# A change to a kernel

A Trainium2 kernel in raw Bass for eight cores. Each change is traced through the code before it is run; then its result is given, and at the end why.

## The inputs

From the reference program:

~~~python
kernel_name = 'mk_seq_preln_d1_jaxref_1024_888129'
def setup_inputs(seed: int = 0):
    np.random.seed(seed)
    _w = jnp.asarray
    def _L0_attn_setup():
        import jax, jax.numpy as jnp
        import numpy as np
        B, N, DIM = (2, 4096, 1024)
        H, DH, F = (16, 64, 256)
        key = jax.random.key(seed)
        ks = jax.random.split(key, 12)
        s = 1.0 / np.sqrt(DIM)
        inp = {'x': jax.random.normal(ks[0], (B, N, DIM), jnp.float32), 'Wq': jax.random.normal(ks[1], (DIM, H * DH), jnp.float32) * s, 'bq': jax.random.normal(ks[2], (H * DH,), jnp.float32) * 0.02, 'Wk': jax.random.normal(ks[3], (DIM, H * DH), jnp.float32) * s, 'bk': jax.random.normal(ks[4], (H * DH,), jnp.float32) * 0.02, 'Wv': jax.random.normal(ks[5], (DIM, H * DH), jnp.float32) * s, 'bv': jax.random.normal(ks[6], (H * DH,), jnp.float32) * 0.02, 'Wproj': jax.random.normal(ks[7], (H * DH, DIM), jnp.float32) * s, 'bproj': jax.random.normal(ks[8], (DIM,), jnp.float32) * 0.02, 'wq_feat': jax.random.normal(ks[9], (DH, F), jnp.float32) / np.sqrt(DH), 'wk_feat': jax.random.normal(ks[10], (DH, F), jnp.float32) / np.sqrt(DH)}
        return inp
    _L0_attn_in = _L0_attn_setup()
    def _L0_ffn_setup():
        import jax, jax.numpy as jnp
        import numpy as np
        D_MODEL = 1024
        D_FF = 4096
        NUM_EXPERTS = 8
        B, N = (16, 1024)
        key = jax.random.key(seed)
        ks = jax.random.split(key, 7)
        s_in = 1.0 / np.sqrt(D_MODEL)
        s_ff = 1.0 / np.sqrt(D_FF)
        return {'x': jax.random.normal(ks[0], (B, N, D_MODEL), dtype=jnp.float32), 'Wr': jax.random.uniform(ks[1], (D_MODEL, NUM_EXPERTS), jnp.float32, -s_in, s_in), 'br': jax.random.uniform(ks[2], (NUM_EXPERTS,), jnp.float32, -s_in, s_in), 'W1': jax.random.uniform(ks[3], (NUM_EXPERTS, D_MODEL, D_FF), jnp.float32, -s_in, s_in), 'b1': jax.random.uniform(ks[4], (NUM_EXPERTS, D_FF), jnp.float32, -s_in, s_in), 'W2': jax.random.uniform(ks[5], (NUM_EXPERTS, D_FF, D_MODEL), jnp.float32, -s_ff, s_ff), 'b2': jax.random.uniform(ks[6], (NUM_EXPERTS, D_MODEL), jnp.float32, -s_ff, s_ff)}
    _L0_ffn_in = _L0_ffn_setup()
    _d = {
        "L0_attn_x": _L0_attn_in["x"],
        "L0_attn_Wq": _L0_attn_in["Wq"],
        "L0_attn_bq": _L0_attn_in["bq"],
        "L0_attn_Wk": _L0_attn_in["Wk"],
        "L0_attn_bk": _L0_attn_in["bk"],
        "L0_attn_Wv": _L0_attn_in["Wv"],
        "L0_attn_bv": _L0_attn_in["bv"],
        "L0_attn_Wproj": _L0_attn_in["Wproj"],
        "L0_attn_bproj": _L0_attn_in["bproj"],
        "L0_attn_wq_feat": _L0_attn_in["wq_feat"],
        "L0_attn_wk_feat": _L0_attn_in["wk_feat"],
        "L0_ffn_Wr": _L0_ffn_in["Wr"],
        "L0_ffn_br": _L0_ffn_in["br"],
        "L0_ffn_W1": _L0_ffn_in["W1"],
        "L0_ffn_b1": _L0_ffn_in["b1"],
        "L0_ffn_W2": _L0_ffn_in["W2"],
        "L0_ffn_b2": _L0_ffn_in["b2"],
    }
    _x0 = _d["L0_attn_x"]
    _d["L0_attn_x"] = jax.random.normal(jax.random.fold_in(jax.random.key(seed), 1), (8, 8192, 1024), dtype=_x0.dtype)
    del _x0
    return _d
~~~

## The kernel

This version passes the check below. Parts that the changes do not touch are left out, as marked.

~~~python
import contextlib
import numpy as np
import ml_dtypes
import concourse.bass as bass
import concourse.mybir as mybir
from concourse.bass_utils import run_bass_kernel_spmd
F32 = mybir.dt.float32
BF16 = mybir.dt.bfloat16
I32 = mybir.dt.int32
AF = mybir.ActivationFunctionType
ALU = mybir.AluOpType
AXX = mybir.AxisListType.X
N_CORES = 8
SEQ = 8192
D = 1024
H = 16
FD = 256
DFF = 4096
NEXP = 8
TG = 512
NG = SEQ // TG
NSUB = SEQ // 128
NU = 8 * NG
# ... lines 24 to 32 stand in the diff
SMALL0 = 16512
MAIN0 = 20352
MAIN_END = MAIN0 + 204 * KB
W1_BLOCKS = [(0, 1), (1, 3), (3, 6), (6, 12), (12, 20), (20, 32)]
W2_BLOCKS = [(0, 8), (8, 18), (18, 25), (25, 32)]
F1_ORDER = [(t, fc) for f0, f1e in W1_BLOCKS for t in range(3) for fc in range(f0, f1e)]
F1_ORDER += [(t, fc) for t in range(3, NCT) for fc in range(32)]
F1_POS = {tf: i for i, tf in enumerate(F1_ORDER)}
F1_DONE = [max(F1_POS[(t, fc)] for fc in range(32)) + 1 for t in range(NCT)]
def build_program():
    nc = bass.Bass("TRN2", target_bir_lowering=False)
    x_d = nc.dram_tensor("x", [SEQ, D], F32, kind="ExternalInput")
    wq_d = nc.dram_tensor("wq", [2, 128, 8, 512], F32, kind="ExternalInput")
    wk_d = nc.dram_tensor("wk", [2, 128, 8, 512], F32, kind="ExternalInput")
    wv_d = nc.dram_tensor("wv", [2, 128, 8, 512], F32, kind="ExternalInput")
    wp_d = nc.dram_tensor("wp", [2, 128, 8, 512], F32, kind="ExternalInput")
    bc_d = nc.dram_tensor("bcols", [128, 16], F32, kind="ExternalInput")
    bvr_d = nc.dram_tensor("bvrep", [128, D], F32, kind="ExternalInput")
    bpr_d = nc.dram_tensor("bprep", [128, D], F32, kind="ExternalInput")
    wqf_d = nc.dram_tensor("wqf", [128, FD], F32, kind="ExternalInput")
    wkf_d = nc.dram_tensor("wkf", [128, FD], F32, kind="ExternalInput")
    wr_d = nc.dram_tensor("wr", [128, 512], F32, kind="ExternalInput")
    rc_d = nc.dram_tensor("rconst", [128, 24], F32, kind="ExternalInput")
    w1_d = nc.dram_tensor("w1", [NEXP * 32, 128, D], F32, kind="ExternalInput")
    b1_d = nc.dram_tensor("b1", [NEXP * 128, 32], F32, kind="ExternalInput")
# ... lines 58 to 64 stand in the diff
    y_scr = nc.dram_tensor("yscr", [SEQ, D], BF16, kind="Internal")
    ctx = contextlib.ExitStack()
    def at(name, shape, dt, off):
        return nc.alloc_sbuf_tensor_at(name, shape, dt, offset=off)
    small_at = [SMALL0]
    def small(name, shape, dt):
        n = 4 * int(np.prod(shape[1:]))
        t = at(name, shape, dt, small_at[0])
        small_at[0] += (n + 31) // 32 * 32
        assert small_at[0] <= MAIN0
        return t
    def main(name, shape, dt, kb):
        return at(name, shape, dt, MAIN0 + int(kb * KB))
# ... lines 78 to 87 stand in the diff
    cand = small("cand", [128, 8], F32)
    cand2 = small("cand2", [128, 8], F32)
    smax = small("smax", [128, 1], F32)
    eseli = small("eseli", [128, 1], I32)
    b1selT = small("b1selT", [128, 32], F32)
    bcols = small("bcols_s", [128, 16], F32)
    bkc, bqc = bcols[:, 0:8], bcols[:, 8:16]
    warm = small("warm", [128, 1], F32)
    bst = small("bst", [128, 48], F32)
    mv = [small(f"mv{i}", [128, 8], F32) for i in range(2)]
    lnv = [small(f"lnv{i}", [128, 4], F32) for i in range(2)]
    rstd = [small(f"rstd{i}", [128, 4], F32) for i in range(2)]
    bsty = small("bsty", [128, 48], F32)
    mvy = small("mvy", [128, 8], F32)
    lnvy = small("lnvy", [128, 4], F32)
    rstdy = small("rstdy", [128, 4], F32)
    nmy = small("nmy", [128, 4], F32)
    nmry = small("nmry", [128, 4], F32)
    wk = main("wk_s", [128, 2, 8, 512], BF16, 0)
    wv = main("wv_s", [128, 2, 8, 512], BF16, 16)
    wq = main("wq_s", [128, 2, 8, 512], BF16, 32)
    wp = main("wp_s", [128, 2, 8, 512], BF16, 48)
    xnT = [main(f"xnT{i}", [128, 8, TG], BF16, 64 + 8 * i) for i in range(2)]
# ... lines 111 to 122 stand in the diff
    wr = main("wr_s", [128, 512], F32, 120)
    qp = [main(f"qp{i}", [128, 2048], BF16, 128.25 + 4 * i) for i in range(RING)]
    y = [main(f"y{i}", [128, D], BF16, 172.25 + 2 * i) for i in range(8)]
    b0 = 188.25
# ... lines 127 to 138 stand in the diff
    b2rep = main("b2rep", [128, D], F32, 88)
    w2a = main("w2a", [128, 18, D], BF16, 92)
    w2b = main("w2b", [128, 14, D], BF16, 176)
    w2 = [w2a[:, i, :] for i in range(18)] + [w2b[:, i, :] for i in range(14)]
    hb = [main(f"hb{i}", [128, 32, TC], BF16, 128 + 16 * i) for i in range(3)]
# ... lines 144 to 157 stand in the diff
    s_const = sem("s_const")
    s_wkf = sem("s_wkf")
    s_wqf = sem("s_wqf")
# ... lines 161 to 164 left out
    s_ms = sem("s_memset")
    s_d = sem("s_dve_chain")
    s_xa = [sem(f"s_xa{i}") for i in range(8)]
    s_va = sem("s_va")
    s_ln = sem("s_ln")
# ... lines 170 to 177 left out
    s_vmm = sem("s_vmm")
    s_vev = sem("s_vev")
    s_kf = sem("s_kf")
# ... lines 181 to 202 stand in the diff
    s_x1 = sem("s_x1")
    s_x1st = [sem(f"s_x1st{i}") for i in range(8)]
    s_vy = sem("s_vy")
    s_rstdy = sem("s_rstdy")
# ... lines 207 to 212 stand in the diff
    s_rdve = sem("s_router_dve")
    s_rpe = sem("s_router_pe")
    s_gb1 = sem("s_gb1")
# ... lines 216 to 219 left out
    s_x1c = [sem(f"s_x1c{i}") for i in range(3)]
    s_f1 = sem("s_f1")
    s_hev = sem("s_hev")
# ... lines 223 to 229 stand in the diff
        elif n < Y_ACT[0]:
            eng.wait_ge(s_yd, n + 1)
        else:
            eng.wait_ge(s_yd, n + 1 - len(Y_ACT))
    def sp_prog(sp):
# ... lines 235 to 239 left out
        def load_xn(g):
            sp.wait_ge(s_xst[g % 2], 16 * (NG // 2))
            if g < 2:
                sp.wait_ge(s_vmm, 8 * (NG - 1 + g))
            else:
                sp.wait_ge(s_qmm, 8 * (g - 1))
            sp.dma_start(out=xnT[g % 2][:, :, :], in_=xn_scr[g]).then_inc(s_xnl[g % 2], 16)
        sp.dma_start(out=eye[:, :], in_=eye_d[:, :]).then_inc(s_eye, 16)
        for n in range(4):
            load_xa(n)
        sp.dma_start(out=bcols[:, :], in_=bc_d[:, :]).then_inc(s_bc, 16)
        sp.wait_ge(s_wk[0], 16)
        sp.dma_start(out=bvrep[:, :], in_=bvr_d[:, :]).then_inc(s_bv, 16)
        for n in range(4, 8):
            load_xa(n)
        sp.wait_ge(s_wv[1], 16)
# ... lines 256 to 262 stand in the diff
                for s in range(4):
                    load_xa(4 * (g + 2) + s)
            if g < 2:
# ... lines 266 to 279 left out
        for u in range(NSLOT + 1):
            if u % 8 == 1 and 2 <= (u + 15) // 8 < NG:
                load_xn((u + 15) // 8)
# ... lines 283 to 295 stand in the diff
                sp.dma_start(out=x1_scr[n * 128:(n + 1) * 128, :], in_=xb[n % 8][:, :]
                             ).then_inc(s_x1st[n % 8], 16)
            w = u - LAG_P - 6
            if w >= 0 and w % 4 < 2 and w // 4 < NSUB // 2:
                n = 2 * (w // 4) + w % 4
                wait_y(sp, n)
# ... lines 302 to 314 stand in the diff
        for t in range(NCT):
            if t + 3 < NCT:
                sp.wait_ge(s_f1, F1_DONE[t])
                load_yt(sp, t + 3)
            for n in (2 * t, 2 * t + 1):
# ... lines 320 to 322 left out
                if n + 3 < NSUB:
                    sp.wait_ge(s_ost[n % 3], 16 * (n // 3 + 1))
                    load_x1(sp, n + 3)
        for i in range(3):
            sp.wait_ge(s_ost[i], 16 * len(range(i, NSUB, 3)))
    def load_yt(sp, t):
        for n in (2 * t, 2 * t + 1):
            sp.wait_ge(s_yst[n % 8], 16 * (n // 8 + 1))
        sp.dma_start_transpose(out=ytc[t % 3][:, :, :], in_=y_scr[t * TC:(t + 1) * TC, :]
                               ).then_inc(s_ytc[t % 3], 16)
    def load_x1(sp, n):
        sp.wait_ge(s_x1st[n % 8], 16 * (n // 8 + 1))
        sp.dma_start(out=x1c[n % 3][:, :], in_=x1_scr[n * 128:(n + 1) * 128, :]
                     ).then_inc(s_x1c[n % 3], 16)
    def act_prog(act):
# ... lines 338 to 351 left out
        def rstd_y(j):
            s = 2 * (j % 2)
            rstd_of(s_vy, 2 * (j + 1), mvy[:, 2 * s + 1:2 * s + 4:2], lnvy[:, s:s + 2],
                    rstdy[:, s:s + 2], s_rstdy)
        def apply_y(n):
            s = n % 4
            c = 2 * (n - Y_ACT[0])
            act.activation(nmy[:, s:s + 1], mvy[:, 2 * s:2 * s + 1], AF.Copy, bias=0.0,
                           scale=-1.0).then_inc(s_nmr, 1)
            act.wait_ge(s_rstdy, n // 2 + 1)
            act.wait_ge(s_nmr, c + 1)
# ... lines 363 to 388 stand in the diff
            act.activation(xnT[g][:, 4 * half:4 * half + 4, s * 128:(s + 1) * 128],
                           PTb[n % 4][:, 0:512].rearrange("p (c t) -> p c t", t=128),
                           AF.Copy).then_inc(s_tev, 1)
        def k_ev(g, p):
            act.wait_ge(s_kmm, 8 * g + p + 1)
            act.activation(kT[:, p, :], PKV[p % 2] if g == 0 else PK[:, :], AF.Identity, bias=bkc[:, p:p + 1], scale=1.0
                           ).then_inc(s_kev, 1)
        def k_exp(g, p):
            n = 8 * g + p
            for par in range(2):
                act.wait_ge(s_kf, 2 * n + par + 1)
                if par == 0 and n >= 2:
                    act.wait_ge(s_ctx, n - 1)
# ... lines 402 to 408 stand in the diff
            if fc == 0 and u >= RING:
                act.wait_ge(s_n, u - RING + 1)
            act.activation(qp[u % RING][:, fc * 1024:(fc + 1) * 1024], PF[fc][:, :], AF.Exp
                           ).then_inc(s_qexp, 1)
        act.wait_ge(s_ms, 1)
# ... lines 414 to 427 left out
        for g in range(NG):
            for p in range(8):
# ... lines 430 to 432 left out
                if g + 1 < NG:
                    k_ev(g + 1, p)
                elif p >= 1:
                    if p == 1:
                        act.wait_ge(s_const, 16 * N_CONST)
                    q_ev(p - 1)
                if p == 4 and g + 3 < NG:
                    rstd_a(g + 3)
        for u in range(NSLOT + 1):
            if u + LAG_Q < NU:
                q_ev(u + LAG_Q)
# ... lines 444 to 453 stand in the diff
                for n in (w // 2, w // 2 + 1):
                    if n in Y_ACT:
                        apply_y(n)
        act.wait_ge(s_gb1, 16)
        for n, (t, fc) in enumerate(F1_ORDER):
            act.wait_ge(s_f1, n + 1)
            act.activation(hb[t % 3][:, fc, :], P1[n % 4], AF.Relu, bias=b1selT[:, fc:fc + 1],
                           scale=1.0).then_inc(s_hev, 1)
    def dve_prog(dve):
        n_d = [0]
        def mark(ins):
            n_d[0] += 1
            ins.then_inc(s_d, 1)
            return n_d[0]
        def stats_a(g, s):
# ... lines 469 to 472 left out
            c = mark(dve.bn_stats(bst[:, b + 6:b + 12], xa[n % 8][:, 512:1024]))
            dve.wait_ge(s_d, c)
# ... lines 475 to 477 left out
        def apply_a(g, s):
# ... lines 479 to 481 left out
            elif s == 0:
                dve.wait_ge(s_rstd, g + 4)
            if g in (2, 3):
                dve.wait_ge(s_tp, 8 * (g - 2) + 2 * s + 2)
            elif g >= 4 and s == 0:
                dve.wait_ge(s_xtr[g % 2], 64 * (g // 2 - 1))
# ... lines 488 to 500 stand in the diff
                dve.wait_ge(s_bv, 16)
            dve.wait_ge(s_vmm, 8 * g + p + 1)
            dve.tensor_tensor(v[g % 2][:, s, half * 8:half * 8 + 8, 0:64],
                              (PKV[p % 2] if g == 0 else PV[:, :])
# ... lines 505 to 547 stand in the diff
            b = 12 * s
            dve.wait_ge(s_x1, w + 1)
            c = mark(dve.bn_stats(bsty[:, b + 6 * half:b + 6 * half + 6],
                                  xb[n % 8][:, half * 512:half * 512 + 512]))
            if half == 1:
                dve.wait_ge(s_d, c)
                dve.bn_aggr(mvy[:, 2 * s:2 * s + 2],
                            bsty[:, b:b + 12].rearrange("p (a b) -> p a b", b=6)
                            ).then_inc(s_vy, 1)
        def apply_y(n):
# ... lines 558 to 573 stand in the diff
            apply_a(0, s - 1)
        apply_a(0, 3)
# ... lines 576 to 583 left out
        for g in range(NG):
            for p in range(8):
                if p > 0:
                    c_acc(g, p - 1)
                elif g > 0:
                    c_acc(g - 1, 7)
                if g + 1 < NG:
# ... lines 591 to 593 left out
                if g + 3 < NG:
                    if p < 4:
# ... lines 596 to 630 stand in the diff
                          ).then_inc(s_rdve, 1)
        dve.wait_ge(s_rpe, 1)
        c = mark(dve.scalar_tensor_tensor(score[:, :], PK[:, 0:8], 1.0 / SEQ, rc[:, 0:8],
                                          ALU.mult, ALU.add))
        dve.wait_ge(s_d, c)
        c = mark(dve.reduce_max(smax[:, :], score[:, :], axis=AXX))
        dve.wait_ge(s_d, c)
        c = mark(dve.tensor_scalar(cand[:, :], score[:, :], smax[:, :], -8.0, ALU.is_ge,
                                   ALU.mult))
        dve.wait_ge(s_d, c)
        c = mark(dve.tensor_tensor(cand2[:, :], cand[:, :], rc[:, 8:16], ALU.add))
        dve.wait_ge(s_d, c)
        dve.tensor_reduce(eseli[:, :], cand2[:, :], AXX, ALU.min).then_inc(s_rdve, 1)
        dve.wait_ge(s_gb2, 16)
        for n in range(NSUB):
            xt = x1c[n % 3]
            dve.wait_ge(s_x1c[n % 3], 16 * (n // 3 + 1))
            c = mark(dve.tensor_tensor(xt[:, :], xt[:, :], b2rep[:, :], ALU.add))
            dve.wait_ge(s_d, c)
            for half in range(2):
                dve.wait_ge(s_f2, 2 * n + half + 1)
                dst = xt[:, half * 512:half * 512 + 512]
                dve.tensor_tensor(dst, P2[2 * (n % 2) + half], dst, ALU.add).then_inc(s_oc, 1)
    def pe_prog(pe):
        def t_a(g, p):
            n, s, half = 8 * g + p, p // 2, p % 2
            if half == 0:
# ... lines 658 to 660 left out
            for c in range(4):
                c0 = (4 * half + c) * 128
                i_t = pe.transpose(PTb[n % 4][:, c * 128:(c + 1) * 128],
                                   xn[g % 2][:, s, c0:c0 + 128], eye[:, :])
            i_t.then_inc(s_tp, 1)
        def k_proj(g, p):
            if p == 0 and g < 2:
                pe.wait_ge(s_tev, 8 * (g + 1))
            elif p == 0:
# ... lines 670 to 673 left out
            elif g == 1 and p == 0:
                pe.wait_ge(s_vev, 8)
# ... lines 676 to 679 left out
            for dc in range(8):
                i_k = pe.matmul(PKV[p % 2] if g == 0 else PK[:, :],
                                wk[:, p // 4, dc, (p % 4) * 128:(p % 4) * 128 + 128],
                                xnT[g % 2][:, dc, :], start=(dc == 0), stop=(dc == 7))
            i_k.then_inc(s_kmm, 1)
        def v_proj(g, p):
            s, half = p % 4, p // 4
            if g == 0 and s == 0:
                pe.wait_ge(s_wv[half], 16)
            if g == 0 and p < 2:
                pe.wait_ge(s_kev, 7 + p)
            elif g == 0:
                pe.wait_ge(s_vev, p - 1)
            else:
                pe.wait_ge(s_vev, 8 * g + p)
            for dc in range(8):
                i_v = pe.matmul(PKV[p % 2] if g == 0 else PV[:, :], xnT[g % 2][:, dc, s * 128:(s + 1) * 128],
                                wv[:, half, dc, :],
                                start=(dc == 0), stop=(dc == 7))
            i_v.then_inc(s_vmm, 1)
        def k_feat(g, p):
# ... lines 701 to 704 left out
            for s in range(4):
                for par in range(2):
                    i_f = pe.matmul(PF[par][:, s * 256:(s + 1) * 256],
                                    kT[64 * par:64 * par + 64, p, s * 128:(s + 1) * 128],
                                    wkf[64 * par:64 * par + 64, :], start=True, stop=True)
                    if s == 3:
                        i_f.then_inc(s_kf, 1)
        def k_ctx(g, p):
            n = 8 * g + p
            pe.wait_ge(s_kexp, 2 * n + 2)
            if p == 0:
# ... lines 716 to 755 stand in the diff
            pe.wait_ge(s_qev, u + 1)
            for fc in range(2):
                if u >= 1:
                    pe.wait_ge(s_qexp, 2 * u - 1 + fc)
                elif fc == 0:
                    pe.wait_ge(s_kexp, 2 * NU)
                for par in range(2):
                    i_f = pe.matmul(PF[fc][:, par * 512:(par + 1) * 512],
                                    wqf[64 * par:64 * par + 64, fc * 128:(fc + 1) * 128],
# ... lines 765 to 832 stand in the diff
        for p in range(8):
            k_proj(0, p)
# ... lines 835 to 840 left out
        pe.wait_ge(s_ms, 3)
        for g in range(NG):
            for p in range(8):
                k_feat(g, p)
                if g + 1 < NG:
                    k_proj(g + 1, p)
                elif p >= 1:
                    q_proj(p - 1)
                if p > 0:
                    k_ctx(g, p - 1)
                elif g > 0:
# ... lines 852 to 861 stand in the diff
                num(u - LAG_N)
            if 0 <= u - LAG_P < NU:
                proj(u - LAG_P)
            if u + LAG_Q < NU:
# ... lines 866 to 881 stand in the diff
        def f1(t, fc):
            n = F1_POS[(t, fc)]
            if n >= 4:
                pe.wait_ge(s_hev, n - 3)
            for dc in range(8):
                i_f = pe.matmul(P1[n % 4], w1[:, fc, dc, :],
                                ytc[t % 3][:, dc, :], start=(dc == 0), stop=(dc == 7))
            i_f.then_inc(s_f1, 1)
        def f2(t, k, fc0, fc1):
            st, half = k // 2, k % 2
            for fc in range(fc0, fc1):
                i_f = pe.matmul(P2[k], hb[t % 3][:, fc, st * 128:(st + 1) * 128],
                                w2[fc][:, half * 512:half * 512 + 512],
                                start=(fc == 0), stop=(fc == 31))
            if fc1 == 32:
                i_f.then_inc(s_f2, 1)
        for b, (f0, f1e) in enumerate(W1_BLOCKS):
            pe.wait_ge(s_gw1[b], 16)
            for t in range(3):
                if b == 0:
                    pe.wait_ge(s_ytc[t], 16)
                for fc in range(f0, f1e):
                    f1(t, fc)
        for t in range(NCT):
            pe.wait_ge(s_hev, F1_DONE[t])
            if t == 0:
                for q, (f0, f1e) in enumerate(W2_BLOCKS):
                    pe.wait_ge(s_gw2[q], 16)
                    for k in range(4):
                        f2(0, k, f0, f1e)
# ... lines 912 to 915 left out
            if t + 3 < NCT:
                pe.wait_ge(s_ytc[t % 3], 16 * ((t + 3) // 3 + 1))
# ... lines 918 to 923 stand in the diff
        pool.dma_start(out=wkf[:, :], in_=wkf_d[:, :]).then_inc(s_wkf, 16)
        for i in range(2):
# ... lines 926 to 928 left out
        pool.dma_start(out=wq[:, :, :, :], in_=wq_d.rearrange("i p d c -> p i d c")).then_inc(s_wq, 16)
        pool.wait_ge(s_kmm, 48)
# ... lines 931 to 942 stand in the diff
            pool.dma_start(out=w1[:, f0:f1e, :, :],
                           in_=w1_d[bass.ds(e * 32 + f0, f1e - f0), :, :]
# ... lines 945 to 949 left out
        for i in range(8):
            pool.wait_ge(s_x1st[i], 16 * (NSUB // 8))
# ... lines 952 to 954 left out
        for i in range(8):
            pool.wait_ge(s_yst[i], 16 * (NSUB // 8))
        w2_src = w2_d.rearrange("(k p) c -> p k c", p=128)
        for q, (f0, f1e) in enumerate(W2_BLOCKS):
            dst = w2a[:, f0:f1e, :] if f1e <= 18 else w2b[:, f0 - 18:f1e - 18, :]
            pool.dma_start(out=dst, in_=w2_src[:, bass.ds(e * 32 + f0, f1e - f0), :]
# ... lines 961 to 967 left out
    ctx.close()
# ... lines 969 to 974 left out
def _stage_inputs(L0_attn_x, L0_attn_Wq, L0_attn_bq, L0_attn_Wk, L0_attn_bk, L0_attn_Wv,
# ... lines 976 to 978 left out
    f32 = np.float32
    def c(a):
        return np.ascontiguousarray(np.asarray(a, dtype=f32))
    def rows(a):
        return np.ascontiguousarray(np.broadcast_to(c(a).reshape(1, -1), (128, a.size)))
    x = c(L0_attn_x)
# ... lines 985 to 1001 stand in the diff
        "wq": halves(L0_attn_Wq), "wk": halves(L0_attn_Wk), "wv": halves(L0_attn_Wv),
        "wp": halves(L0_attn_Wproj), "bcols": np.ascontiguousarray(np.concatenate(
            [c(L0_attn_bk).reshape(8, 128).T, c(L0_attn_bq).reshape(8, 128).T], axis=1)),
        "bvrep": rows(L0_attn_bv), "bprep": rows(L0_attn_bproj),
        "wqf": wqf, "wkf": wkf, "wr": wr, "rconst": rconst,
        "w1": np.ascontiguousarray(c(L0_ffn_W1).reshape(NEXP, 8, 128, 32, 128)
                                   .transpose(0, 3, 2, 1, 4)).reshape(NEXP * 32, 128, D),
        "b1": np.ascontiguousarray(c(L0_ffn_b1).reshape(NEXP, 32, 128).transpose(0, 2, 1)
# ... lines 1010 to 1016 stand in the diff
        m = dict(common)
        m["x"] = np.ascontiguousarray(x[core])
        in_maps.append(m)
    return in_maps
def kernel(**inputs):
# ... lines 1022 to 1024 left out
    out = np.stack([np.asarray(r["out"], dtype=np.float32) for r in res.results], axis=0)
    return out
~~~

## The check

Each version is built for the chip and then run in the instruction-level simulator with its race detector on. The run must end, and the outputs must be finite and agree with the reference within bounds. A version can fail by a data race, a semaphore race, a deadlock, NaN or inf, wrong values, a read of memory that it has not written, or a refusal by the build. The simulator fills memory that was never written with NaN and refuses most reads of bytes that still belong to an earlier tile.

## Change 1, to the kernel above

~~~diff
--- before.py
+++ after.py
@@ -24,9 +24,9 @@
 TC = 256
 NCT = SEQ // TC
 LAG_Q = 7
-LAG_N = 10
-LAG_P = 18
-RING = 11
+LAG_N = 2
+LAG_P = 12
+RING = 4
 NSLOT = NU + LAG_P + 8
 Y_ACT = range(52, 63)
 KB = 1024
@@ -58,7 +58,6 @@
     w2_d = nc.dram_tensor("w2", [NEXP * DFF, D], F32, kind="ExternalInput")
     b2_d = nc.dram_tensor("b2", [NEXP, D], F32, kind="ExternalInput")
     eye_d = nc.dram_tensor("eyebf", [128, 128], BF16, kind="ExternalInput")
-    eyef_d = nc.dram_tensor("eyef", [128, 128], F32, kind="ExternalInput")
     out_d = nc.dram_tensor("out", [SEQ, D], F32, kind="ExternalOutput")
     x1_scr = nc.dram_tensor("x1scr", [SEQ, D], F32, kind="Internal")
     xn_scr = nc.dram_tensor("xnscr", [NG, 128, 8, TG], BF16, kind="Internal")
@@ -78,10 +77,12 @@
     def sem(name):
         return ctx.enter_context(nc.semaphore(name))
     epscol = small("epscol", [128, 1], F32)
-    eyef = small("eyef_s", [128, 128], F32)
     ones128 = small("ones128", [128, 128], F32)
     part = small("part", [128, 1], F32)
-    ones32 = small("ones32", [128, 32], BF16)
+    self32 = small("self32", [128, 136], F32)
+    selb = small("selb", [128, 136], BF16)
+    dsm = small("dsm", [128, 8], F32)
+    rec = small("rec", [128, 8], F32)
     rc = small("rconst_s", [128, 24], F32)
     rsum = small("rsum", [128, 8], F32)
     score = small("score", [128, 8], F32)
@@ -111,12 +112,12 @@
     kT = main("kT", [128, 8, TG], BF16, 80)
     v = [main(f"v{i}", [128, 4, H, 65], BF16, 88 + 8.125 * i) for i in range(2)]
     kp = [main(f"kp{i}", [128, 2, 1024], BF16, 104.25 + 4 * i) for i in range(2)]
-    ctxacc = main("ctxacc", [65, H * FD], F32, 112.25)
+    ctxacc = main("ctxacc", [128, 32, 65], F32, 112.25)
     xa = [main(f"xa{i}", [128, D], F32, 128.25 + 4 * i) for i in range(8)]
     xn = [main(f"xn{i}", [128, 4, D], BF16, 160.25 + 8 * i) for i in range(2)]
     bvrep = main("bvrep_s", [128, D], F32, 176.25)
-    drow = [main(f"drow{i}", [128, 4 * TG], F32, 8 * i) for i in range(2)]
-    dinvb = [main(f"dinvb{i}", [128, TG], F32, 122 + 2 * i) for i in range(3)]
+    attk = [main(f"attk{i}", [128, 4, D], BF16, 8 * i) for i in range(2)]
+    yacc = main("yacc", [128, D], F32, 122)
     attT = [main(f"attT{i}", [128, 8, TG], BF16, 16 + 8 * i) for i in range(2)]
     qT = main("qT", [128, 8, TG], BF16, 80)
     xb = [main(f"xb{i}", [128, D], F32, 88 + 4 * i) for i in range(8)]
@@ -127,12 +128,9 @@
     eye = main("eye", [128, 128], BF16, b0)
     wqf = main("wqf_s", [128, FD], BF16, b0 + 0.25)
     wkf = main("wkf_s", [128, FD], BF16, b0 + 0.75)
-    ctxT = main("ctxT", [128, 32, 64], BF16, b0 + 1.25)
-    ks = main("ks", [128, 32, 32], BF16, b0 + 5.25)
+    ctxT = main("ctxT", [128, 32, 65], BF16, b0 + 1.25)
     bprep = main("bprep_s", [128, D], F32, b0 + 7.25)
     dsb = main("dsb", [128, TG], F32, b0 + 11.25)
-    dre = main("dre", [64, 64], F32, b0 + 13.25)
-    drr = main("drr", [64, 64], F32, b0 + 13.5)
     w1 = main("w1_s", [128, 32, 8, 128], BF16, 0)
     ytc = [main(f"ytc{i}", [128, 8, TC], BF16, 64 + 4 * i) for i in range(3)]
     x1c = [main(f"x1c{i}", [128, D], F32, 76 + 4 * i) for i in range(3)]
@@ -144,14 +142,14 @@
     PF = [ctx.enter_context(nc.psum_tensor(f"pf{i}", [128, 1024], F32)) for i in range(2)]
     PK = ctx.enter_context(nc.psum_tensor("pk", [128, 512], F32))
     PV = ctx.enter_context(nc.psum_tensor("pv", [128, 512], F32))
-    PC = ctx.enter_context(nc.psum_tensor("pc", [128, 512], F32))
-    PT = ctx.enter_context(nc.psum_tensor("pt", [128, 512], F32))
-    PTb = [b.bitcast(BF16) for b in (PT[:, :], PC[:, :], PF[1][:, 0:512], PF[1][:, 512:1024])]
-    PD = PC[:, :]
-    PX = [PV[:, :], PK[:, :]]
+    PN = ctx.enter_context(nc.psum_tensor("pn", [128, 1024], F32))
+    PC, PT = PN[:, 0:512], PN[:, 512:1024]
+    PTb = [b.bitcast(BF16) for b in (PT, PC, PF[1][:, 0:512], PF[1][:, 512:1024])]
+    PNv = PN[:, :].rearrange("p (b c) -> p b c", c=512)[:, :, 0:260
+                                                        ].rearrange("p b (k d) -> p b k d", d=65)
     PKV = [PK[:, :], PV[:, :]]
     P1 = [PF[0][:, 0:256], PF[0][:, 512:768], PF[1][:, 0:256], PF[1][:, 512:768]]
-    P2 = [PK[:, :], PV[:, :], PC[:, :], PT[:, :]]
+    P2 = [PK[:, :], PV[:, :], PC, PT]
     s_eye = sem("s_eye")
     s_bc = sem("s_bcols")
     s_bv = sem("s_bv")
@@ -181,22 +179,14 @@
     s_kexp = sem("s_kexp")
     s_ctx = sem("s_ctx")
     s_cev = sem("s_cev")
-    s_ctf = sem("s_ctf")
-    s_cfin = sem("s_cfin")
     s_xnl = [sem(f"s_xnl{i}") for i in range(2)]
     s_qmm = sem("s_qmm")
     s_qev = sem("s_qev")
     s_qf = sem("s_qf")
     s_qexp = sem("s_qexp")
-    s_dmm = sem("s_dmm")
-    s_dadd = sem("s_dadd")
-    s_dre = sem("s_dre")
-    s_drc = sem("s_drc")
-    s_drow = sem("s_drow")
-    s_shf = sem("s_shf")
-    s_drz = sem("s_drz")
     s_n = sem("s_n")
     s_att = sem("s_att")
+    s_atr = [sem(f"s_atr{i}") for i in range(4)]
     s_pr = sem("s_pr")
     s_xb = [sem(f"s_xb{i}") for i in range(8)]
     s_xbp = sem("s_xbp")
@@ -207,6 +197,7 @@
     s_yd = sem("s_y_dve")
     s_ya = sem("s_y_act")
     s_nmr = sem("s_nmr")
+    s_yacc = sem("s_yacc")
     s_ysm = sem("s_ysm")
     s_wr = sem("s_wr")
     s_yst = [sem(f"s_yst{i}") for i in range(8)]
@@ -223,7 +214,7 @@
     s_f2 = sem("s_f2")
     s_oc = sem("s_oc")
     s_ost = [sem(f"s_ost{i}") for i in range(3)]
-    N_CONST = 3
+    N_CONST = 2
     def wait_y(eng, n):
         if n in Y_ACT:
             eng.wait_ge(s_ya, n - Y_ACT[0] + 1)
@@ -256,7 +247,6 @@
         for n in range(8, 16):
             load_xa(n)
         sp.dma_start(out=bprep[:, :], in_=bpr_d[:, :]).then_inc(s_const, 16)
-        sp.dma_start(out=eyef[:, :], in_=eyef_d[:, :]).then_inc(s_const, 16)
         sp.dma_start(out=rc[:, :], in_=rc_d[:, :]).then_inc(s_const, 16)
         for g in range(NG):
             if 4 <= g + 2 < NG:
@@ -283,13 +273,20 @@
             if u % 2 == 1 and 0 <= (u - LAG_P + 8) // 2 < NSUB:
                 n = (u - LAG_P + 8) // 2
                 if n < 8:
-                    sp.wait_ge(s_cfin, 8)
+                    sp.wait_ge(s_cev, NU)
                     sp.wait_ge(s_qf, 2 * (u - 2))
                 else:
                     wait_y(sp, n - 8)
                     sp.wait_ge(s_x1st[n % 8], 16 * (n // 8))
                 sp.dma_start(out=xb[n % 8][:, :], in_=x_d[n * 128:(n + 1) * 128, :]
                              ).then_inc(s_xb[n % 8], 16)
+            if u >= 10 and (u - 10) % 8 < 4 and (u - 10) // 8 < NG:
+                g, s = (u - 10) // 8, (u - 10) % 8
+                sp.wait_ge(s_att, 8 * (g + 1))
+                if g >= 2:
+                    sp.wait_ge(s_pr, 8 * (g - 1))
+                sp.dma_start_transpose(out=attT[g % 2][:, :, s * 128:(s + 1) * 128],
+                                       in_=attk[g % 2][:, s, :]).then_inc(s_atr[s], 16)
             if u % 2 == 0 and 0 <= (u - LAG_P - 2) // 2 < NSUB:
                 n = (u - LAG_P - 2) // 2
                 sp.wait_ge(s_x1, 2 * n + 2)
@@ -302,13 +299,12 @@
                 sp.dma_start(out=y_scr[n * 128:(n + 1) * 128, :], in_=y[n % 8][:, :]
                              ).then_inc(s_yst[n % 8], 16)
             if u == 3:
-                sp.wait_ge(s_cfin, 8)
+                sp.wait_ge(s_cev, NU)
                 sp.dma_start(out=wr[:, :], in_=wr_d[:, :]).then_inc(s_wr, 16)
-            if u in (NU + 9, NU + 11, NU + 13):
-                if u == NU + 9:
-                    sp.wait_ge(s_qmm, NU)
-                    sp.wait_ge(s_qf, 2 * NU)
-                load_yt(sp, (u - NU - 9) // 2)
+            if u in (NU - 9, NU - 8, NU - 1):
+                t = (NU - 9, NU - 8, NU - 1).index(u)
+                sp.wait_ge(s_qmm, NU if t == 2 else NU - 8)
+                load_yt(sp, t)
         sp.wait_ge(s_gw1[2], 16)
         for n in range(3):
             load_x1(sp, n)
@@ -363,26 +359,10 @@
             act.activation(nmry[:, s:s + 1], nmy[:, s:s + 1], AF.Identity, bias=0.0,
                            scale=rstdy[:, s:s + 1]).then_inc(s_nmr, 1)
             act.wait_ge(s_nmr, c + 2)
-            act.wait_ge(s_ysm, (n - 8) // 2 + 1)
+            act.wait_ge(s_yacc, n - 7)
             act.wait_ge(s_yst[n % 8], 16 * (n // 8))
             act.activation(y[n % 8][:, :], xb[n % 8][:, :], AF.Identity,
                            bias=nmry[:, s:s + 1], scale=rstdy[:, s:s + 1]).then_inc(s_ya, 1)
-        def d_regroup(hf):
-            act.wait_ge(s_dadd, hf + 1)
-            if hf >= 1:
-                act.wait_ge(s_drc, hf)
-            act.dma_start(out=dre[:, :],
-                          in_=dsb[0:128:16, :].rearrange("h (a b) -> h a b", b=64)
-                          ).then_inc(s_dre, 16)
-        def d_back(hf):
-            act.wait_ge(s_drc, hf + 1)
-            if hf == 0:
-                act.wait_ge(s_drz, 2)
-            if hf >= 2:
-                act.wait_ge(s_shf, 4 * (hf - 1))
-            for r0 in (0, 32):
-                act.dma_start(out=drow[hf % 2][r0:128:64, :].rearrange("p (a b) -> p a b", b=64),
-                              in_=drr[:, :]).then_inc(s_drow, 16)
         def t_ev(g, p):
             n, s, half = 8 * g + p, p // 2, p % 2
             act.wait_ge(s_tp, n + 1)
@@ -402,7 +382,7 @@
                 act.activation(kp[p % 2][:, par, :], PF[par][:, :], AF.Exp).then_inc(s_kexp, 1)
         def q_ev(n):
             act.wait_ge(s_qmm, n + 1)
-            act.activation(qT[:, n % 8, :], PX[(n - LAG_Q) % 2] if n >= LAG_Q else PK[:, :], AF.Identity,
+            act.activation(qT[:, n % 8, :], PK[:, :], AF.Identity,
                            bias=bqc[:, n % 8:n % 8 + 1], scale=1.0).then_inc(s_qev, 1)
         def q_exp(u, fc):
             act.wait_ge(s_qf, 2 * u + fc + 1)
@@ -444,10 +424,6 @@
             if u < NU:
                 q_exp(u, 0)
                 q_exp(u, 1)
-            if u % 4 == 0 and 4 <= u <= NU:
-                d_regroup(u // 4 - 1)
-            if u % 4 == 2 and 6 <= u <= NU + 2:
-                d_back((u - 6) // 4)
             w = u - LAG_P - 4
             if w >= 0 and w % 4 == 0 and w < NU:
                 rstd_y(w // 4)
@@ -488,13 +464,18 @@
             dve.tensor_scalar(xn[g % 2][:, s, :], xa[n % 8][:, :],
                               mv[g % 2][:, 2 * s:2 * s + 1], rstd[g % 2][:, s:s + 1], ALU.subtract, ALU.mult).then_inc(s_aff, 1)
         def c_acc(g, p):
-            dst = ctxacc[:, p * 512:(p + 1) * 512]
+            src = PC[:, 0:260].rearrange("p (a b) -> p a b", b=65)
+            dst = ctxacc[:, 4 * p:4 * p + 4, :]
             dve.wait_ge(s_ctx, 8 * g + p + 1)
             if g == 0:
-                dve.tensor_copy(dst, PC[0:65, :]).then_inc(s_cev, 1)
+                dve.tensor_copy(dst, src).then_inc(s_cev, 1)
             else:
                 dve.wait_ge(s_cev, 8 * (g - 1) + p + 1)
-                dve.tensor_tensor(dst, PC[0:65, :], dst, ALU.add).then_inc(s_cev, 1)
+                if g < NG - 1:
+                    dve.tensor_tensor(dst, src, dst, ALU.add).then_inc(s_cev, 1)
+                else:
+                    dve.tensor_tensor(ctxT[:, 4 * p:4 * p + 4, :], src, dst, ALU.add
+                                      ).then_inc(s_cev, 1)
         def v_ev(g, p):
             s, half = p % 4, p // 4
             if g == 0 and p == 0:
@@ -505,43 +486,29 @@
                               .rearrange("p (a b) -> p a b", b=64),
                               bvrep[:, half * 512:half * 512 + 512]
                               .rearrange("p (a b) -> p a b", b=64), ALU.add).then_inc(s_vev, 1)
-        def c_fin(p):
-            pv = PT[:, 0:260].rearrange("p (a b) -> p a b", b=65)
-            dve.wait_ge(s_ctf, p + 1)
-            dve.tensor_copy(ctxT[:, 4 * p:4 * p + 4, :], pv[:, :, 0:64])
-            dve.tensor_copy(ks[:, 4 * p:4 * p + 4, 16 * (p % 2)], pv[:, :, 64]).then_inc(s_cfin, 1)
         def att(n):
             g, p = n // 8, n % 8
             dve.wait_ge(s_n, n + 1)
-            dve.wait_ge(s_shf, n + 1)
+            c = mark(dve.tensor_scalar(dsm[:, :].rearrange("p (b k) -> p b k", k=4),
+                                       PNv[:, :, :, 64], 1e-6, None, ALU.add))
+            dve.wait_ge(s_d, c)
+            c = mark(dve.reciprocal(rec[:, :], dsm[:, :]))
+            dve.wait_ge(s_d, c)
             if p == 0 and g >= 2:
-                dve.wait_ge(s_pr, 8 * (g - 1))
-            dve.tensor_tensor(attT[g % 2][:, p, :], PX[(n + LAG_N) % 2], dinvb[n % 3][:, :], ALU.mult
-                              ).then_inc(s_att, 1)
-        def spread(n):
-            dve.wait_ge(s_drow, 32 * (n // 4 + 1))
-            if n >= 3:
-                dve.wait_ge(s_att, n - 2)
-            dve.stream_shuffle(dinvb[n % 3][:, :],
-                               drow[n // 4 % 2][:, (n % 4) * TG:(n % 4 + 1) * TG],
-                               [0] * 32).then_inc(s_shf, 1)
-        def d_add(hf):
-            dve.wait_ge(s_dmm, hf + 1)
-            if hf >= 1:
-                dve.wait_ge(s_dre, 16 * hf)
-            dve.tensor_scalar(dsb[:, :], PD, 1e-6, None, ALU.add).then_inc(s_dadd, 1)
-        def d_rec(hf):
-            dve.wait_ge(s_dre, 16 * (hf + 1))
-            if hf >= 1:
-                dve.wait_ge(s_drow, 32 * hf)
-            dve.reciprocal(drr[:, :], dre[:, :]).then_inc(s_drc, 1)
+                for s in range(4):
+                    dve.wait_ge(s_atr[s], 16 * (g - 1))
+            dve.tensor_tensor(attk[g % 2][:, :, p * 128:(p + 1) * 128]
+                              .rearrange("p s (b d) -> p b s d", d=64),
+                              PNv[:, :, :, 0:64],
+                              rec[:, :].rearrange("p (b k) -> p b k", k=4).unsqueeze(3)
+                              .to_broadcast([128, 2, 4, 64]), ALU.mult).then_inc(s_att, 1)
         def x1_ev(w):
             n, half = w // 2, w % 2
             dve.wait_ge(s_pr, w + 1)
             if half == 0:
                 dve.wait_ge(s_xbp, n + 1)
             dst = xb[n % 8][:, half * 512:half * 512 + 512]
-            dve.tensor_tensor(dst, PX[(w + LAG_P + 1) % 2], dst, ALU.add).then_inc(s_x1, 1)
+            dve.tensor_tensor(dst, PV[:, :], dst, ALU.add).then_inc(s_x1, 1)
         def stats_y(w):
             n, half = w // 2, w % 2
             s = n % 4
@@ -558,16 +525,18 @@
             s = n % 4
             dve.wait_ge(s_rstdy, n // 2 + 1)
             if n >= 8:
-                dve.wait_ge(s_ysm, (n - 8) // 2 + 1)
+                dve.wait_ge(s_yacc, n - 7)
                 dve.wait_ge(s_yst[n % 8], 16 * (n // 8))
             dve.tensor_scalar(y[n % 8][:, :], xb[n % 8][:, :], mvy[:, 2 * s:2 * s + 1],
                               rstdy[:, s:s + 1], ALU.subtract, ALU.mult).then_inc(s_yd, 1)
         dve.memset(epscol[:, :], 1e-5).then_inc(s_ms, 1)
         for i in range(2):
             dve.memset(v[i][:, :, :, 64:65], 1.0).then_inc(s_ms, 1)
-        dve.memset(ks[:, :, :], 0.0).then_inc(s_ms, 1)
         dve.memset(ones128[:, :], 1.0).then_inc(s_ms, 1)
-        dve.memset(ones32[:, :], 1.0).then_inc(s_ms, 1)
+        for t in (self32, selb):
+            dve.memset(t[:, 0:8], 0.0).then_inc(s_ms, 1)
+            dve.memset(t[:, 8:16], 1.0).then_inc(s_ms, 1)
+            dve.memset(t[:, 16:136], 0.0).then_inc(s_ms, 1)
         stats_a(0, 0)
         for s in range(1, 4):
             stats_a(0, s)
@@ -596,35 +565,22 @@
                         stats_a(g + 3, p)
                     else:
                         apply_a(g + 3, p - 4)
-                if g == NG - 1 and p >= 2:
-                    if p == 2:
-                        dve.wait_ge(s_ms, 5)
-                    c_fin(p - 2)
         for u in range(NSLOT + 1):
             if u == 0:
                 c_acc(NG - 1, 7)
-                c_fin(6)
-            if u == 1:
-                c_fin(7)
-            if u % 4 == 1 and 5 <= u <= NU + 1:
-                d_add((u - 5) // 4)
             if 0 <= u - LAG_N < NU:
                 att(u - LAG_N)
             if 0 <= u - LAG_P < NU:
                 x1_ev(u - LAG_P)
                 stats_y(u - LAG_P)
-            if 0 <= u - LAG_N + 1 < NU:
-                spread(u - LAG_N + 1)
             w = u - LAG_P - 5
             if w >= 0 and w % 4 < 2 and w // 4 < NSUB // 2:
                 n = 2 * (w // 4) + w % 4
                 if n not in Y_ACT:
                     apply_y(n)
-            if u % 4 == 2 and 6 <= u <= NU + 2:
-                d_rec((u - 6) // 4)
         dve.wait_ge(s_wr, 16)
-        dve.wait_ge(s_ysm, NSUB // 2)
-        c = mark(dve.scalar_tensor_tensor(dsb[:, :], PT[:, :], 1.0, wr[:, :], ALU.mult,
+        dve.wait_ge(s_ysm, 1)
+        c = mark(dve.scalar_tensor_tensor(dsb[:, :], PT, 1.0, wr[:, :], ALU.mult,
                                           ALU.mult, accum_out=part[:, :]))
         dve.wait_ge(s_d, c)
         dve.tensor_scalar(rsum[:, :], rc[:, 16:24], part[:, :], None, ALU.mult
@@ -716,40 +672,26 @@
                 pe.wait_ge(s_vev, 8 * (g + 1))
             if n >= 1:
                 pe.wait_ge(s_cev, n)
-            for par in range(2):
+            for i in range(4):
+                par, fc = i // 2, i % 2
                 for s in range(4):
-                    i_c = pe.matmul(PC[0:65, par * 256:(par + 1) * 256],
+                    f0 = s * 256 + fc * 128
+                    i_c = pe.matmul(PC[:, 65 * i:65 * i + 65],
+                                    kp[p % 2][:, par, f0:f0 + 128],
                                     v[g % 2][:, s, 2 * p + par, :],
-                                    kp[p % 2][:, par, s * 256:(s + 1) * 256],
                                     start=(s == 0), stop=(s == 3))
             i_c.then_inc(s_ctx, 1)
-        def ctx_t(p):
-            pe.wait_ge(s_cev, 8 * (NG - 1) + p + 1)
-            if p >= 1:
-                pe.wait_ge(s_cfin, p)
-            for i in range(4):
-                c0 = p * 512 + i * 128
-                i_t = pe.transpose(PT[:, i * 65:(i + 1) * 65], ctxacc[:, c0:c0 + 128],
-                                   eyef[0:65, 0:65])
-            i_t.then_inc(s_ctf, 1)
         def q_proj(n):
-            g, p, u = n // 8, n % 8, n - LAG_Q
+            g, p = n // 8, n % 8
             if p == 0:
                 pe.wait_ge(s_xnl[g % 2], 16 * (g // 2 + 1))
             if n == 0:
                 pe.wait_ge(s_wq, 16)
                 pe.wait_ge(s_kev, NU)
-            elif u < 0:
+            else:
                 pe.wait_ge(s_qev, n)
-            elif u == 0:
-                pe.wait_ge(s_vev, NU)
-            elif u < LAG_N:
-                pe.wait_ge(s_qev, n - 1)
-            else:
-                pe.wait_ge(s_att, u - LAG_N + 1)
             for dc in range(8):
-                i_q = pe.matmul(PX[u % 2] if u >= 0 else PK[:, :],
-                                wq[:, p // 4, dc, (p % 4) * 128:(p % 4) * 128 + 128],
+                i_q = pe.matmul(PK[:, :], wq[:, p // 4, dc, (p % 4) * 128:(p % 4) * 128 + 128],
                                 xnT[g % 2][:, dc, :], start=(dc == 0), stop=(dc == 7))
             i_q.then_inc(s_qmm, 1)
         def q_feat(u):
@@ -765,68 +707,34 @@
                                     qT[64 * par:64 * par + 64, u % 8, :], start=True, stop=True)
                 i_f.then_inc(s_qf, 1)
         def num(n):
-            p, u = n % 8, n + LAG_N
-            if n == 0:
-                pe.wait_ge(s_cfin, 8)
-            if u > LAG_P:
-                pe.wait_ge(s_x1, u - LAG_P)
-            else:
-                pe.wait_ge(s_qev, u + LAG_Q - 1)
+            p = n % 8
+            pe.wait_ge(s_cev, NU)
+            if n >= 1:
+                pe.wait_ge(s_att, n)
             pe.wait_ge(s_qexp, 2 * n + 2)
-            for fc in range(2):
-                for par in range(2):
-                    c0 = fc * 1024 + par * 512
-                    i_n = pe.matmul(PX[u % 2][64 * par:64 * par + 64, :],
-                                    ctxT[:, 4 * p + 2 * par + fc, :],
-                                    qp[n % RING][:, c0:c0 + 512], start=(fc == 0),
-                                    stop=(fc == 1))
+            for par in range(2):
+                for s in range(4):
+                    c0 = par * 512 + s * 65
+                    for fc in range(2):
+                        f0 = fc * 1024 + par * 512 + s * 128
+                        i_n = pe.matmul(PN[:, c0:c0 + 65], qp[n % RING][:, f0:f0 + 128],
+                                        ctxT[:, 4 * p + 2 * par + fc, :],
+                                        start=(fc == 0), stop=(fc == 1))
             i_n.then_inc(s_n, 1)
-        def den(hf):
-            if hf == 0:
-                pe.wait_ge(s_cfin, 8)
-            else:
-                pe.wait_ge(s_dadd, hf)
-            pe.wait_ge(s_qexp, 8 * (hf + 1))
-            for k in range(2):
-                for fc in range(2):
-                    for j in range(4):
-                        pair, par = 4 * hf + 2 * (j % 2) + k, j // 2
-                        c0 = fc * 1024 + par * 512
-                        i_d = pe.matmul(PD[32 * j:32 * j + 32, :],
-                                        ks[:, 4 * (pair % 8) + 2 * par + fc, :],
-                                        qp[pair % RING][:, c0:c0 + 512],
-                                        start=(k == 0 and fc == 0),
-                                        stop=(k == 1 and fc == 1))
-            i_d.then_inc(s_dmm, 1)
         def proj(w):
-            g, s, half, u = w // 8, (w % 8) // 2, w % 2, w + LAG_P
-            if w % 8 == 0:
-                pe.wait_ge(s_att, 8 * (g + 1))
+            g, s, half = w // 8, (w % 8) // 2, w % 2
+            if half == 0:
+                pe.wait_ge(s_atr[s], 16 * (g + 1))
             if w == 0:
                 pe.wait_ge(s_wp, 16)
-            if u - 1 + LAG_Q < NU:
-                pe.wait_ge(s_qev, u + LAG_Q)
-            elif u - 1 - LAG_N < NU:
-                pe.wait_ge(s_att, u - LAG_N)
+                pe.wait_ge(s_vev, NU)
             else:
-                pe.wait_ge(s_x1, w - 1)
+                pe.wait_ge(s_x1, w)
             for dc in range(8):
-                i_p = pe.matmul(PX[(u + 1) % 2], attT[g % 2][:, dc, s * 128:(s + 1) * 128],
+                i_p = pe.matmul(PV[:, :], attT[g % 2][:, dc, s * 128:(s + 1) * 128],
                                 wp[:, half, dc, :],
                                 start=(dc == 0), stop=(dc == 7))
             i_p.then_inc(s_pr, 1)
-        def y_sum(j):
-            wait_y(pe, 2 * j)
-            wait_y(pe, 2 * j + 1)
-            if j == 0:
-                pe.wait_ge(s_ms, 6)
-            for half in range(2):
-                for k in range(2):
-                    r0 = 32 * (half + 2 * k)
-                    i_s = pe.matmul(PT[r0:r0 + 32, :], ones32[:, :],
-                                    y[(2 * j + k) % 8][:, half * 512:half * 512 + 512],
-                                    start=(j == 0), stop=(j == NSUB // 2 - 1))
-            i_s.then_inc(s_ysm, 1)
         pe.wait_ge(s_eye, 16)
         for p in range(8):
             t_a(0, p)
@@ -852,10 +760,6 @@
                     k_ctx(g - 1, 7)
                 if g + 1 < NG:
                     v_proj(g + 1, p)
-                if g == NG - 1 and p >= 2:
-                    if p == 2:
-                        pe.wait_ge(s_const, 16 * N_CONST)
-                    ctx_t(p - 2)
         pe.wait_ge(s_wqf, 16)
         for u in range(NSLOT):
             if 0 <= u - LAG_N < NU:
@@ -866,16 +770,21 @@
                 q_proj(u + LAG_Q)
             if u == 0:
                 k_ctx(NG - 1, 7)
-                ctx_t(6)
-            if u == 1:
-                ctx_t(7)
             if u < NU:
                 q_feat(u)
-            if u % 4 == 0 and 4 <= u <= NU:
-                den(u // 4 - 1)
-            w = u - LAG_P - 7
-            if w >= 0 and w % 4 == 0 and w // 4 < NSUB // 2:
-                y_sum(w // 4)
+        pe.wait_ge(s_ms, 10)
+        pe.wait_ge(s_att, NU)
+        pe.wait_ge(s_yacc, NSUB - 2)
+        for half in range(2):
+            pe.matmul(PT, self32[:, 8 - 8 * half:136 - 8 * half],
+                      yacc[:, half * 512:half * 512 + 512], start=(half == 0), stop=False)
+        for n in (NSUB - 2, NSUB - 1):
+            wait_y(pe, n)
+            for half in range(2):
+                i_s = pe.matmul(PT, selb[:, 8 - 8 * half:136 - 8 * half],
+                                y[n % 8][:, half * 512:half * 512 + 512], start=False,
+                                stop=(n == NSUB - 1 and half == 1))
+        i_s.then_inc(s_ysm, 1)
         pe.wait_ge(s_rdve, 1)
         pe.matmul(PK[:, 0:8], ones128[:, :], rsum[:, :], start=True, stop=True
                   ).then_inc(s_rpe, 1)
@@ -918,6 +827,14 @@
                 for fc in range(32):
                     f1(t + 3, fc)
     def pool_prog(pool):
+        def y_add(n):
+            wait_y(pool, n)
+            if n == 0:
+                pool.tensor_copy(yacc[:, :], y[0][:, :]).then_inc(s_yacc, 1)
+            else:
+                pool.wait_ge(s_yacc, n)
+                pool.tensor_tensor(yacc[:, :], yacc[:, :], y[n % 8][:, :], ALU.add
+                                   ).then_inc(s_yacc, 1)
         pool.wait_ge(s_xa[0], 16)
         for i in range(2):
             pool.dma_start(out=wk[:, i, :, :], in_=wk_d[i]).then_inc(s_wk[i], 16)
@@ -931,12 +848,14 @@
         pool.dma_start(out=wp[:, :, :, :], in_=wp_d.rearrange("i p d c -> p i d c")).then_inc(s_wp, 16)
         pool.wait_ge(s_const, 16 * N_CONST)
         pool.wait_ge(s_kmm, NU)
-        for i in range(2):
-            pool.memset(drow[i][:, :], 1.0).then_inc(s_drz, 1)
         for n in range(NSUB):
             pool.wait_ge(s_xb[n % 8], 16 * (n // 8 + 1))
             pool.tensor_tensor(xb[n % 8][:, :], xb[n % 8][:, :], bprep[:, :], ALU.add
                                ).then_inc(s_xbp, 1)
+            if n >= 8:
+                y_add(n - 8)
+        for n in range(NSUB - 8, NSUB - 2):
+            y_add(n)
         pool.wait_ge(s_rdve, 2)
         e = pool.value_load(eseli[0:1, 0:1])
         for b, (f0, f1e) in enumerate(W1_BLOCKS):
@@ -985,17 +904,15 @@
     wqf = np.ascontiguousarray(np.concatenate([c(L0_attn_wq_feat)] * 2, axis=0))
     wkf = np.ascontiguousarray(np.concatenate([c(L0_attn_wk_feat)] * 2, axis=0))
     eyebf = np.eye(128, dtype=np.float32).astype(ml_dtypes.bfloat16)
-    eyef = np.eye(128, dtype=f32)
     wrt = c(L0_ffn_Wr).T
-    wr = np.zeros((4, 32, 512), dtype=f32)
-    for j in range(4):
-        wr[j, 0:NEXP] = wrt[:, (j % 2) * 512:(j % 2) * 512 + 512]
-    wr = wr.reshape(128, 512)
+    wr = np.zeros((128, 512), dtype=f32)
+    wr[0:NEXP] = wrt[:, 0:512]
+    wr[NEXP:2 * NEXP] = wrt[:, 512:1024]
     rconst = np.zeros((128, 24), dtype=f32)
     rconst[:, 0:8] = c(L0_ffn_br)[None, :]
     rconst[:, 8:16] = np.arange(8, dtype=f32)[None, :] + 8.0
-    for j in range(4):
-        rconst[32 * j:32 * j + NEXP, 16:24] = np.eye(NEXP, dtype=f32)
+    for j in range(2):
+        rconst[NEXP * j:NEXP * (j + 1), 16:24] = np.eye(NEXP, dtype=f32)
     def halves(a):
         return np.ascontiguousarray(c(a).reshape(8, 128, 2, 512).transpose(2, 1, 0, 3))
     common = {
@@ -1010,7 +927,7 @@
                                    ).reshape(NEXP * 128, 32),
         "w2": c(L0_ffn_W2).reshape(NEXP * DFF, D),
         "b2": c(L0_ffn_b2).reshape(NEXP, D),
-        "eyebf": eyebf, "eyef": eyef,
+        "eyebf": eyebf,
     }
     in_maps = []
     for core in range(N_CORES):
~~~

### Trace

1. Diff, in order.
 - Constants: LAG_N 2, LAG_P 12, RING 4, NSLOT 148.
 - `eyef` is removed; `self32`, `selb`, `dsm` and `rec` are added in the small area.
 - `ctxacc` becomes [128,32,65]. `attk` sits at 0 and 8 KB, `yacc` at 122, `ctxT` becomes 65 wide.
 - PSUM: `PN` takes two banks, as PC and PT; PK serves q, PV serves proj.
 - Semaphores: `s_atr[4]` and `s_yacc` are added; the denominator chain goes. N_CONST is 2.
 - SP: transposes attk to attT, and loads ytc earlier.
 - ACT: regroup DMAs go; apply_y waits on `s_yacc`.
 - DVE: new c_acc, att and memsets. PE: new k_ctx, num, proj; `y_sum` goes, one closing sum comes. Pool: `y_add`.
 - Host: wr and rconst relaid.

2. Space. The small area is 3840 bytes. Through `selb` it holds 32+512+32+544+544 = 1664; the remaining names bring it to 2976. `ctxacc` takes 8320 bytes, so it ends at 120.375 KB and overlaps `wr` at 120. The `wr` load waits `s_cev, NU`, after the last ctxacc read. `yacc` is 122 to 126, the ring 128.25 to 144.25, and ctxT ends at b0+5.3125, below bprep. PSUM is 4+1+1+2 = 8 banks. Closed.

3. Are the new layouts consistent? k_ctx writes column block i = 2*par+fc, features on partitions, and c_acc puts it at 4p+i. num reads `ctxT[:, 4*p+2*par+fc, :]` with qp at fc*1024+par*512+s*128, giving tokens by 65 at par*512+65s. `PNv` is (par, s, 65), with column 64 the denominator. `rec` is indexed par*4+s, and attk receives channel p*128+par*64+d. The transpose gives channels on partitions. Each fc pair finishes before the next start in its bank, and the Trainium skill's PSUM page says a start clears bits and not data, so finished columns survive.

4. Router sum. The slice from 8 puts ones in output rows 0-7, the slice from 0 in rows 8-15. Only the first matmul starts. wr and rconst use the same rows. The memsets total 1+2+1+3+3 = 10, which is PE's wait. `s_yacc` reaches 62 = NSUB-2; n = 62 and 63 come through wait_y. Values agree.

5. Do the slots deadlock? num(n) at PE slot n+2 waits att(n-1), DVE slot n+1. q_exp(u) waits `s_n, u-3`, issued by slot u-2. The transpose of group g is at SP slot 8g+10+s and waits att(8g+7), DVE slot 8g+9; proj uses it at 8g+12+2s. xb[n] is loaded at SP slot 2n+5 and waits y(n-8), slot at most 2n+1. Pool's y_add(n-8) then needs a y already due; xbp(n+1) is needed only at slot 2n+14. The last y is slot 142, its store 143. No cycle.

6. Reused tiles. attT[g%2] is guarded by `s_pr, 8*(g-1)`; attk by `s_atr[s], 16*(g-1)`; y by `s_yacc, n-7` and s_yst. ytc[0] and ytc[1] (64-72 KB) load once s_qmm is 120, when xnT[0] is spent; ytc[2] waits 128. Closed.

7. The removed `y_sum` carried waits: `wait_y(pe, 2*j)` and `wait_y(pe, 2*j+1)`, every fourth slot. Did anything besides the y slots lean on them? `mvy` has four slots, s = n%4. DVE's bn_aggr(n) writes `mvy[:, 2*s:2*s+2]` after waiting only `s_x1` and its own s_d. ACT reads it in rstd_y and, for n in 52..62, in `act.activation(nmy..., mvy[:, 2*s:2*s+1]...)`. So bn_aggr(n+4) must follow ACT's reads for n. Before the change, y_sum(28) (n = 56, 57) ran at PE slot 18+7+112 = 137, ahead of proj(121) at 139, whose s_pr releases x1_ev(121) and bn_aggr(60). That gave the order.

8. Middle trip after the change, n = 52. ACT handles 52 and 53 at slot 12+4+104 = 120. q_exp(121) follows on the same queue, which the Trainium skill calls strict FIFO for ScalarE. It feeds num(121), then att(121) at DVE slot 123; bn_aggr(56) is w = 113, slot 125. Ordered. For m = 54: ACT slot 124, att(125) at DVE slot 127, bn_aggr(58) at 129. Ordered.

9. n = 56. ACT runs rstd_y(28) and apply_y(56) at slot 128. The last q_exp is q_exp(127), slot 127, before them, so no later s_qexp carries their completion. bn_aggr(60) is w = 121, DVE slot 133. Possible routes:
 - DVE waits on ACT directly through s_rstdy only in its own apply_y, and n = 52..62 are skipped.
 - x1_ev(120) waits `s_xbp, 61`: Pool at n = 60, behind y_add(51); xb[60] is loaded at SP slot 125 behind wait_y(52).
 - proj(120) waits s_atr[0], transpose at SP slot 130. The y store with wait_y(56) is also in slot 130 (w = 112), but the transpose block stands before it. SP has so far waited only y(55), at slot 127.
 - proj(121) waits `s_x1, 121`, DVE's own work.
 None passes through ACT's work for n = 56.

10. Could rstd_of or another unseen line close it? rstd_of runs on ACT and waits s_vy; it cannot hold DVE. The stats_y body is fully printed. Thus ACT's reads of mvy[:, 0:2] for n = 56 and DVE's bn_aggr(60) write are unordered, and if ACT fell behind, y(56) would use row block 60's mean.

11. Weighing: layouts, space and progress close. The surviving fault is mvy in the tail, where for n = 56 the removed PE waits on y were the only path from ACT's reads back to DVE's bn_aggr(60). In usual timing ACT is some slots ahead, so values would likely be right, but a race detector following semaphore order should report it. The forecast is a data race.

Verdict before the run: it fails with a data race (chance of passing: 22 in 100).

### Result

The version failed with a data race.

~~~text
RaceCondition: Single-core race (core 0)
WRITE(mvy_68) without proper synchronization with prior op READ(mvy_68) which is Activation instruction #892, but this WRITE is only synchronized with Activation instructions through #891.
Prior Instruction I-3634 : ACT Activation out=[dt.float32@lnvy_69_set:[[4, 128], [1, 2]]] in=[dt.float32@mvy_68_set+1:[[8, 128], [2, 2]], dt.float32@epscol_43_set:[[1, 128], [1, 1]], 1, 0] func=ActivationFunctionType.Ln  update:S[s_ln]++1
Current Instruction I-8508 : DVE BNStatsAggregate out=[dt.float32@mvy_68_set:[[8, 128], [1, 2]]] in=[dt.float32@bsty_67_set:[[48, 128], [1, 12]]]  update:S[s_vy]++1
~~~

## Trying a fix

Steps 9 and 10 found it: ACT's Ln read of mvy_68 (#892) is rstd_y(28)'s, DVE's write is bn_aggr(60), and #891 is q_exp(127, 1). Rows 61 to 63 have the same gap. bn_aggr needs a direct wait on ACT's y(n-4).

~~~diff
--- before.py
+++ after.py
@@ -519,4 +519,6 @@
             if half == 1:
                 dve.wait_ge(s_d, c)
+                if n - 4 in Y_ACT:
+                    wait_y(dve, n - 4)
                 dve.bn_aggr(mvy[:, 2 * s:2 * s + 2],
                             bsty[:, b:b + 12].rearrange("p (a b) -> p a b", b=6)
~~~

For n = 56 to 63 the write follows s_ya counts 1 to 8, incremented after ACT's reads of the mvy slot. ACT handles n-4 by slot 2n+8, ahead of DVE slot 2n+13, and its rstd_y needs s_vy only through row n-3, so no cycle appears. No space is added. The risk is another ordering that the old y_sum carried and this first report hid; the waits on s_yacc and the closing wait_y calls seem to cover those. Chance of passing: 84 in 100.

The patched version passed the check.

The pass confirms that a direct wait on ACT orders the `mvy` reuse in the simulator; the patched version was not run on a chip. It is a cure and keeps the change, with more order than needed. `s_ya` counts the finished y row, though the slot is free after the mean read, and rows 56 to 59 were already ordered by later exps. The try calls the gap of row 61 the same, but it is narrower. SP waits for y(56) in slot 130 before it issues the slot 131 transpose that `proj(122)` needs, so `bn_aggr(61)` already followed `rstd_y(28)`; only the mean read of `apply_y(57)` was left unordered. Rows 62 and 63 lacked order after both `rstd_y(29)` and their mean reads. No run tested rows 61 to 63 alone.

## Why change 1 failed

A write must be ordered after an earlier read on another engine. Engines synchronise only through semaphores, says the Trainium skill's architecture page, so a lagging ACT would leave block 60's statistics to be read for an earlier row on a chip too. Before the change, `y_sum(28)` at PE slot 137 waited for y(56) and y(57) ahead of `proj(121)` at 139. No run showed wrong values from this race.

The trace in hindsight. The forecast was right. Steps 7 to 9 decided it: they named the four `mvy` slots, the removed `y_sum` waits, and the pair n = 56 against `bn_aggr(60)`. Their slots hold when recounted: ACT 128, DVE 133, PE 137 and 139. Step 9 covers the Ln's variance read with `rstd_y(28)`; step 10 spells out only the effect of a wrong mean, and both belong to the same fault. Step 10 touches the left-out `rstd_of` body but does not rest the verdict on it. The trace worked out only n = 56 in the tail, while the patched version also guards the later rows. Its pass supports the closures of steps 2 to 6 in the simulator, with nothing shown for a chip.

To carry over. When a consumer that waited on another engine's results is removed or moved, list each rotating buffer whose reuse that wait ordered indirectly. Test the last trips, where the per-iteration handshakes have stopped, as `s_qexp` does after `q_exp(127, 1)`.
